# Causal linear attention, layer norms and a routed expert feed-forward network

A Trainium2 kernel in raw Bass, and a series of changes to it. Each change is traced through the code, then its result is given.

The kernel takes the sequence in 16 blocks of 256 rows for two batches and writes its engine programs by hand: PE multiplies, ACT copies and activates, DVE and Pool do elementwise work, and SP moves rows. While the experts of one block run, the attention steps of the next block are interleaved from `STEPS`; the first block uses `FIRST_STEPS`. `state` keeps five slots of running key-value sums: `su` adds through slots 1 to 4, `with_state` reads slots 0 to 3, and `carry` brings slot 4 back to slot 0. Counters such as `att_done` and `state_ready` rise by a fixed amount per block, and `reach` turns a block and an offset into a wait value. `settle` makes DVE or Pool wait for the completion of its own instruction.

## The inputs

The reference program's inputs, by name, type and shape:

~~~text
L0_attn_hidden_states: float32 [2, 4096, 256]
L0_attn_Wq: float32 [256, 256]
L0_attn_Wk: float32 [256, 256]
L0_attn_Wv: float32 [256, 256]
L0_attn_Wo: float32 [256, 256]
L0_attn_norm_w: float32 [32]
L0_ffn_Wg: float32 [8, 256, 256]
L0_ffn_Wu: float32 [8, 256, 256]
L0_ffn_Wd: float32 [8, 256, 256]
L0_ffn_Wr: float32 [256, 8]
L0_ffn_temperature: float32 [1]
~~~

## The kernel

This version passes the check below. Parts that the changes do not touch are left out, as marked.

~~~python
import math
from contextlib import ExitStack
import concourse.bass as bass
from concourse import mybir
B, S, HID = 2, 4096, 256
H, D = 8, 32
E, INNER = 8, 256
P = 128
KT = HID // P
HG = H * D // P
HPG = H // HG
MT = INNER // P
ROWS = 256
BLOCKS = S // ROWS
TILES = B * ROWS // P
TOK = TILES * P
VA = D + 1
C = 64
PAIR = 2 * VA
LN_EPS = 1e-5
RMS_EPS = 1e-5
DENOM_EPS = 1.0
CENTER = 1.0 / math.e
LOWER = 0.5 - math.log(4.0 / 3.0)
UPPER = 0.5
TINY = 1e-8
STEPS = [
    [("xt", 0), ("xt", 1)],
    [],
    [("kv", 0), ("q", 0)],
    [],
    [("q", 1), ("kv", 1)],
    [("keep_x1",)],
    [("kt", 0), ("kt", 1)],
    [],
    [("su", 0), ("su", 1)],
    [],
    [("s", 0), ("s", 1)],
    [],
    [("o", 0), ("norm_stats", 0), ("o", 1)],
    [],
    [("norm_stats", 1)],
    [("norm_apply", 0)],
    [("ot", 0)],
    [("norm_apply", 1), ("carry",)],
    [("wo", 0), ("ot", 1)],
    [("ln2_stats", 0)],
    [("wo", 1), ("ln2_apply", 0)],
    [("ln2_add", 0), ("ln3_stats", 0), ("ln2_stats", 1)],
    [("ln2_apply", 1)],
    [("ln2_add", 1), ("ln3_stats", 1), ("ln3_apply", 0)],
    [],
    [("ln3_apply", 1)],
    [("ft", 0), ("ft", 1), ("ft_out", 0), ("ft_out", 1)],
    [],
]
FIRST_STEPS = [
    [("xt", 0), ("xt", 1)],
    [("kv", 0), ("q", 0)],
    [("q", 1), ("kt", 0)],
    [("su", 0), ("s", 0)],
    [("kv", 1)],
    [("o", 0), ("kt", 1)],
    [("su", 1)],
    [("s", 1), ("norm_stats", 0)],
    [],
    [("o", 1), ("norm_apply", 0)],
    [("ot", 0), ("norm_stats", 1)],
    [("wo", 0)],
    [("norm_apply", 1), ("carry",), ("ln2_stats", 0)],
    [("ot", 1)],
    [("ln2_apply", 0)],
# ... lines 73 to 82 left out
FIRST_WARM = {("kv", 0): 4, ("s", 0): 1, ("kv", 1): 2, ("s", 1): 3, ("o", 1): 4, ("ot", 0): 4, ("wo", 0): 5, ("ot", 1): 5,
              ("wo", 1): 4, ("ft", 0): 10, ("ft", 1): 14}
ROUTER = ("r",)
def psum_steps(steps):
    return [s for after in steps for s in after
            if s[0] in ("xt", "q", "kv", "kt", "s", "o", "su", "ot", "wo", "ft")] + [ROUTER]
PSUM_STEPS, FIRST_PSUM_STEPS = psum_steps(STEPS), psum_steps(FIRST_STEPS)
N_PSUM = len(PSUM_STEPS)
def build_program(nc, x, wq_t, wkv_t, wo_t, norm_w, wg, wu, wd, wr, temperature, out):
    f32, f32r = mybir.dt.float32, mybir.dt.float32r
    ALU, ACT, AX = mybir.AluOpType, mybir.ActivationFunctionType, mybir.AxisListType
    ctx = ExitStack()
    with ctx:
        def sb(name, shape, dt=f32):
            return ctx.enter_context(nc.sbuf_tensor(name, shape, dt))
        def sem(name):
            return ctx.enter_context(nc.semaphore(name))
# ... lines 100 to 102 left out
        wkv_hi, wkv_lo = sb("wkv_hi", [P, KT, 2 * HID], f32r), sb("wkv_lo", [P, KT, 2 * HID], f32r)
        wo_hi, wo_lo = sb("wo_hi", [P, HG, HID], f32r), sb("wo_lo", [P, HG, HID], f32r)
        wr_raw = sb("wr_raw", [P, KT, E])
        wr_hl = sb("wr_hl", [P, KT, 2 * E], f32r)
        wr_h0 = sb("wr_h0", [P, KT, 2 * E], f32r)
        nw = sb("nw", [P, HG])
        temp = sb("temp", [P, 1])
        half_inv_t = sb("half_inv_t", [P, 1])
        xs = sb("xs", [P, TILES, HID])
        rows = sb("rows", [P, TILES, HID])
        xt_hi, xt_lo = sb("xt_hi", [P, KT, TOK], f32r), sb("xt_lo", [P, KT, TOK], f32r)
        q_t = sb("q_t", [P, HG, TOK])
        k_sb = sb("k_sb", [P, TILES, H * D])
        v_sb = sb("v_sb", [P, TILES, H, VA])
        kz = sb("kz", [P, 2, HG, 2, 2 * P])
        shared = sb("shared", [P, TILES * HID])
        probs = [flat.rearrange("p (r b n c) -> p r b n c", r=2, b=2, c=C)
                 for flat in (rows[:, :, :].rearrange("p t n -> p (t n)"), shared[:, :])]
        o_n = shared[:, :].rearrange("p (a b h d) -> p a b h d", a=2, b=2, h=H)
        fin = shared[:, :].rearrange("p (t n) -> p t n", t=TILES)
        state = sb("state", [P, B, 5, HG, PAIR])
        o_sb0 = sb("o_sb0", [P, 2, H, VA])
        o_sq = sb("o_sq", [P, 2, H, VA])
        ot_hi, ot_lo = (xt[:, 0, :].rearrange("p (b n) -> p b n", b=B) for xt in (xt_hi, xt_lo))
        x1 = sb("x1", [P, TILES, HID])
        o_sb = [o_sb0[:, :, :, :], x1[:, :, :].rearrange("p t n -> p (t n)")[:, 0:2 * H * VA]
                .rearrange("p (b h v) -> p b h v", b=2, h=H)]
        ft_hi, ft_lo = sb("ft_hi", [P, KT, TOK], f32r), sb("ft_lo", [P, KT, TOK], f32r)
        h_hi, h_lo = sb("h_hi", [P, 2, MT, TOK], f32r), sb("h_lo", [P, 2, MT, TOK], f32r)
        NSTAGE = 6
        late = sb("late", [P, NSTAGE * 512])
        h_f = late[:, 0:1024].rearrange("p (m n) -> p m n", m=MT)
        acc = late[:, 1024:2048].rearrange("p (t n) -> p t n", t=TILES)
        x1_kept = late[:, 2048:3072].rearrange("p (t n) -> p t n", t=TILES)
        bn1, bn2, bn3, bn4 = (sb(f"bn{n}", [P, TILES, 6]) for n in (1, 2, 3, 4))
        mv1, mv2, mv3, mv4 = (sb(f"mv{n}", [P, TILES, 2]) for n in (1, 2, 3, 4))
        var1, var2, var3, var4 = (sb(f"var{n}", [P, TILES]) for n in (1, 2, 3, 4))
        rstd1, rstd2, rstd3, rstd4 = (sb(f"rstd{n}", [P, TILES]) for n in (1, 2, 3, 4))
        shift1, shift2, shift3, shift4 = (sb(f"shift{n}", [P, TILES]) for n in (1, 2, 3, 4))
        den2, ssq = sb("den2", [P, 2, H]), sb("ssq", [P, 2, H])
        rms_f = rms_in = sb("rms_in", [P, 2, 2, H])
        ident = sb("ident", [P, P])
        causal = sb("causal", [P, 1, C])
        odd_even = sb("odd_even", [P, 2])
        before = sb("before", [P, 1, E, E])
        minus_half, minus_one = sb("minus_half", [P, 2, H]), sb("minus_one", [P, TILES])
        euler = sb("euler", [P, TILES, E])
        rz = sb("rz", [P, TILES, 2, E])
        tanh = sb("tanh", [P, TILES, E])
        logit, inh = rz[:, :, 0, :], tanh
        off, neg_off, dist, zone = (sb(n, [P, TILES, E]) for n in ("off", "neg_off", "dist", "zone"))
        below = rz[:, :, 1, :]
        fallback, rank = (sb(n, [P, TILES, E]) for n in ("fallback", "rank"))
        expo = cube = off
        nearer, as_near = sb("nearer", [P, TILES, E, E]), sb("as_near", [P, TILES, E, E])
        diag = as_near[:, :, :, :].rearrange("p t a b -> p (t a b)")[:, 0:HPG * VA].rearrange("p (j v) -> p j v", j=HPG)
        kinds = sb("kinds", [P, 2, TILES, E])
        sums, guarded, chosen = (sb(n, [P, 2, TILES]) for n in ("sums", "guarded", "chosen"))
        route = sb("route", [P, TILES, E])
        def bank(name):
            return ctx.enter_context(nc.psum_tensor(name, [P, 512], f32))
        gate_ps = bank("gate_ps")
        up_ps = [bank(f"up_ps{m}") for m in range(MT)]
        down_ps = bank("down_ps")
        att_ps = ctx.enter_context(nc.psum_tensor("att_ps", [P, 4, 512], f32))
        def counter(name, per_block, before_first=0):
            return sem(name), per_block, before_first
        x_loaded = counter("x_loaded", 32)
        out_stored = counter("out_stored", 32, 32)
        att_done = counter("att_done", N_PSUM)
        xn_ready = counter("xn_ready", TILES)
        xt_hi_ready = counter("xt_hi_ready", KT)
        xt_ready = counter("xt_ready", KT)
        q_ready = counter("q_ready", HG)
        k_ready = counter("k_ready", 2)
        v_ready = counter("v_ready", 2)
# ... lines 179 to 186 left out
        state_ready = counter("state_ready", 2)
        state_carried = counter("state_carried", 1)
        ot_hi_ready = counter("ot_hi_ready", 2)
        ot_ready = counter("ot_ready", 2)
# ... lines 191 to 200 left out
        rz_copied = counter("rz_copied", 1)
        logit_ready = counter("logit_ready", 1)
        tanh_ready = counter("tanh_ready", 1)
        dist_ready = counter("dist_ready", 1)
        fallback_ready = counter("fallback_ready", 1)
        rank_ready = counter("rank_ready", 1)
        route_ready = counter("route_ready", 1)
# ... lines 208 to 230 left out
        def reach(eng, count, block, k):
            s, per_block, first = count
            base, offset = block
            value = offset * per_block + k + first
            if isinstance(base, int):
                if base * per_block + value > first:
                    eng.wait_ge(s, base * per_block + value)
            else:
                eng.wait_ge(s, base * per_block + value)
        READ_OUT = {ROUTER: (rz_copied, 1)}
        for n in range(KT):
            READ_OUT["xt", n] = (xt_ready, n + 1)
        for n in range(HG):
            READ_OUT["q", n] = (q_ready, n + 1)
        for p in range(2):
# ... lines 246 to 253 left out
        def psum_order(a):
            return FIRST_PSUM_STEPS if isinstance(a[0], int) and a[0] + a[1] == 0 else PSUM_STEPS
        def number_of(step, a):
            return psum_order(a).index(step)
        def att_half(step, a):
            n = number_of(step, a) % 2
            columns = {"q": 512, "kv": 512, "s": 512, "su": B * HG * PAIR, "o": B * HPG * VA}.get(step[0], 256)
            return att_ps[:, 2 * n, :] if step[0] == "q" else att_ps[:, 2 * n:2 * n + 2, 0:columns]
        def prob_of(p, a):
            return probs[0 if psum_order(a) is FIRST_PSUM_STEPS else p]
        def is_last(f):
            return isinstance(f[0], int) and sum(f) == BLOCKS - 1
        def down_banks(f):
            return [down_ps[:, :]] + ([att_ps[:, n, :] for n in range(4)] if is_last(f) else [])
        def down_bank(e, p, f):
            banks = down_banks(f)
            return banks[(2 * e + p) % len(banks)]
        def down_is_read(eng, d, f):
            if d < 2:
                reach(eng, down_copied, f, d + 1)
            else:
                reach(eng, down_read, f, d - 1)
        UNITS = 3 * E
        def unit_src(u):
            return (wg, wu, wd)[u % 3][u // 3, :, :].rearrange("(k p) n -> p k n", p=P)
        def stage(u):
            n = (u + 4) % NSTAGE
            return n, late[:, 512 * n:512 * n + 512].rearrange("p (k n) -> p k n", k=2)
# ... lines 282 to 284 left out
        ATT_W = 3
        def rows_of(dram, b, row):
            return dram[b, bass.ds(row, ROWS), :].rearrange("(c p) n -> p c n", p=P)
        def halves(ap):
            return ap.rearrange("p (a n) -> p a n", a=2)
        def tiles_of(tensor, b):
            return tensor[:, b:TILES:B, :]
        def out_add(engine, eng, p, f):
            ts = slice(2 * p, 2 * p + 2)
            reach(eng, x1_copied, f, 1)
            reach(eng, fin_ready, f, p + 1)
            engine.tensor_tensor(x1_kept[:, ts, :], x1_kept[:, ts, :], fin[:, ts, :], ALU.add).then_inc(out_ready[0], 1)
        block_scope = ctx.enter_context(nc.Block())
        @block_scope.sync
        def _(sp):
            def load_x(row):
                for b in range(B):
                    sp.dma_start(tiles_of(xs, b), rows_of(x, b, row)).then_inc(x_loaded[0], 16)
            def store_out(block, row):
                for p in range(2):
                    reach(sp, out_ready, block, p + 1)
                    sp.dma_start(out[:, bass.ds(row + p * P, P), :].rearrange("b p n -> p b n"),
                                 x1_kept[:, 2 * p:2 * p + 2, :]).then_inc(out_stored[0], 16)
# ... lines 308 to 331 left out
            def products(dst, pairs, before_low=None):
                terms = [(lhs, r_hi) for lhs_parts, (r_hi, _) in pairs for lhs in lhs_parts]
                low_terms = [(l_hi, r_lo) for (l_hi, _), (_, r_lo) in pairs]
                for n, (lhs, rhs) in enumerate(terms + low_terms):
                    if n == len(terms) and before_low:
                        before_low()
                    last = nc.tensor.matmul(dst, lhs, rhs, start=n == 0, stop=n == len(terms + low_terms) - 1)
                return last
            def with_state(p, dst, b, x, i):
                half, tok, c = slice(64 * x, 64 * x + 64), (2 * p + b) * P + C * i, b * HPG * VA + x * PAIR
                for g in range(HG):
                    last = nc.tensor.matmul(dst[C * g:C * g + C, i, c:c + PAIR], q_t[half, g, tok:tok + C],
                                            state[half, b, 2 * p + i, g, :], start=b == 0 and x == i, stop=b == B - 1 and x != i)
                return last
# ... lines 346 to 358 left out
            def o_other(p, dst, a):
                reach(pe, o_own_done, a, p + 1)
                pe.sem_inc(quarters_begun, 1)
                for b in range(B):
                    for x in range(2):
                        last = with_state(p, dst, b, x, 1 - x)
                return last
            def warm(count):
                for _ in range(count):
                    nc.tensor.matmul(gate_ps[:, 0:P], ident[:, :], ident[:, :], start=True, stop=True)
# ... lines 369 to 478 left out
            def up(e, m, f):
                c = slice(m * P, m * P + P)
                def into(dst, n):
                    return products(dst[:, :], [((w_hi[:, 3 * e + n, k, c], w_lo[:, 3 * e + n, k, c]),
                                                 (ft_hi[:, k, :], ft_lo[:, k, :])) for k in range(KT)],
                                    before_low=lambda: reach(pe, ft_ready, f, 2))
                reach(pe, ft_hi_ready, f, 2)
                reach(pe, silu_ready, f, 2 * e + m)
                into(gate_ps, 0).then_inc(gate_done[0], 1)
                reach(pe, h_ready, f, 2 * e + m - 1)
                into(up_ps[m], 1).then_inc(up_done[0], 1)
# ... lines 490 to 505 left out
            def attention(n, a):
                for step in STEPS[n]:
                    att_step(step, a)
            def first_expert(a, f):
                attention(0, a)
                for m in range(MT):
                    up(1, m, f)
                    if m > 0:
                        attention(2 * m, a)
                    down(0, m, f)
                    attention(2 * m + 1, a)
            def rest(a, f):
                for e in range(2, E):
                    for m in range(MT):
                        up(e, m, f)
                        attention(4 * e - 4 + 2 * m, a)
                        down(e - 1, m, f)
                        attention(4 * e - 3 + 2 * m, a)
                up(0, 0, a)
                att_step(ROUTER, a)
                down(E - 1, 0, f)
                up(0, 1, a)
                down(E - 1, 1, f)
# ... lines 529 to 562 left out
        def _(act):
            def copy(dst, src):
                return nc.scalar.activation(dst, src, ACT.Copy)
            def ln_apply(n, k, a, dst, src, tiles, shift, rstd):
                reach(act, rstd_ready[n - 1], a, k)
                for t in tiles:
                    last = nc.scalar.activation(dst[:, t, :], src[:, t, :], ACT.Identity, bias=shift[:, t:t + 1],
                                                scale=rstd[:, t:t + 1])
                return last
            def normalise_x(a):
                for t in range(TILES):
                    ln_apply(1, 1, a, rows, xs, [t], shift1, rstd1).then_inc(xn_ready[0], 1)
            def normalise_out(p, f):
                ln_apply(4, p + 1, f, fin, fin, range(2 * p, 2 * p + 2), shift4, rstd4).then_inc(fin_ready[0], 1)
            def att_step(step, a):
                kind = step[0]
                if step in PSUM_STEPS and kind not in ("s", "su", "ft"):
                    reach(act, att_done, a, number_of(step, a) + 1)
                    src = att_half(step, a)
                if kind == "xt":
# ... lines 583 to 585 left out
                elif kind == "kv":
                    ts = slice(2 * step[1], 2 * step[1] + 2)
                    copy(k_sb[:, ts, :], src[:, :, 0:HID]).then_inc(k_ready[0], 1)
                    copy(v_sb[:, ts, :, 0:D], src[:, :, HID:2 * HID].rearrange("p b (h d) -> p b h d", h=H))\
                        .then_inc(v_ready[0], 1)
                elif kind == "kt":
                    for j in range(2):
                        last = nc.scalar.activation(kz[:, step[1], :, j, :], src, ACT.Copy, scale=odd_even[:, j:j + 1])
                    last.then_inc(kz_ready[0], 1)
                elif kind == "o":
                    p = step[1]
                    reach(act, on_ready, a, p - 1)
                    for i in range(2):
                        last = copy(o_sb[p][:, :, i * HPG:i * HPG + HPG, :],
                                    src[:, i, :].rearrange("p (b j v) -> p b j v", b=B, j=HPG))
                    last.then_inc(o_copied[0], 1)
                    reach(act, rms_in_ready, a, p)
                    reach(act, o_copied, a, p + 1)
                    nc.scalar.activation(o_sq[:, :, :, :], o_sb[p], ACT.Square).then_inc(o_squared[0], 1)
                elif kind == "ot":
                    copy(ot_hi, src).then_inc(ot_hi_ready[0], 1)
                elif kind == "wo":
                    p = step[1]
                    copy(rows[:, 2 * p:2 * p + 2, :], src)\
                        .then_inc(wo_copied[0], 1)
                elif kind == "ft_out":
                    p = step[1]
                    reach(act, att_done, a, number_of(("ft", p), a) + 1)
                    reach(act, up_done, a, 0)
                    copy(ft_hi[:, :, p * 2 * P:(p + 1) * 2 * P], att_half(("ft", p), a))\
                        .then_inc(ft_hi_ready[0], 1)
                elif kind == "ln2_apply":
                    p = step[1]
                    ln_apply(2, p + 1, a, rows, rows, range(2 * p, 2 * p + 2), shift2, rstd2).then_inc(ln2_applied[0], 1)
                elif kind == "ln3_apply":
                    p = step[1]
                    ln_apply(3, p + 1, a, rows, x1, range(2 * p, 2 * p + 2), shift3, rstd3).then_inc(x1n_ready[0], 1)
                elif kind == "r":
                    reach(act, fallback_ready, a, 0)
                    copy(rz[:, :, :, :], src[:, 0, 0:TILES * 2 * E].rearrange("p (t a e) -> p t a e", t=TILES, a=2))\
                        .then_inc(rz_copied[0], 1)
            def router_tanh(a):
                reach(act, logit_ready, a, 1)
                reach(act, fallback_ready, a, 0)
                nc.scalar.activation(tanh[:, :, :], logit, ACT.Tanh, scale=half_inv_t[:, 0:1])\
                    .then_inc(tanh_ready[0], 1)
            def keep_x1(f):
                reach(act, x1_ready, f, 2)
                reach(act, out_stored, f, 0)
                copy(x1_kept[:, :, :], x1[:, :, :]).then_inc(x1_copied[0], 1)
            def silu(e, m, f):
                reach(act, gate_done, f, 2 * e + m + 1)
                reach(act, h_lo_ready, f, 2 * e + m - 1)
                nc.scalar.activation(h_f[:, m, :], gate_ps[:, :], ACT.Silu).then_inc(silu_ready[0], 1)
            def copy_down(p, f):
                reach(act, down_read, f, 0)
                reach(act, down_done, f, p + 1)
                copy(acc[:, 2 * p:2 * p + 2, :], halves(down_bank(0, p, f))).then_inc(down_copied[0], 1)
            def high(e, m, f):
                reach(act, h_ready, f, 2 * e + m + 1)
                reach(act, down_done, f, 2 * e - 2)
                copy(h_hi[:, e % 2, m, :], h_f[:, m, :]).then_inc(h_hi_ready[0], 1)
            def attention(n, a, f=None):
                for step in STEPS[n]:
                    if step[0] == "keep_x1":
                        if f is not None:
                            keep_x1(f)
                    else:
                        att_step(step, a)
            def high_of_unit(u):
                n, raw = stage(u)
                act.wait_ge(stage_loaded[n], 16 * ((u // NSTAGE) + 1))
                copy(w_hi[:, u, :, :], raw).then_inc(w_hi_ready, 1)
            def first_expert(a, f, done):
# ... lines 660 to 677 left out
            def rest(a, f, more=True):
# ... lines 679 to 691 left out
                high(0, 1, a)
            act.wait_ge(att_w_loaded[0], 16)
            copy(wq_hi[:, :, :], wq_raw).then_inc(w_hi_ready, 1)
            normalise_x((0, 0))
            act.wait_ge(att_w_loaded[1], 16)
            copy(wkv_hi[:, :, :], wkv_raw).then_inc(w_hi_ready, 1)
            for step in FIRST_STEPS[0]:
                att_step(step, (0, 0))
            act.wait_ge(wo_scaled, 1)
            copy(wo_hi[:, :, :], wo_raw).then_inc(w_hi_ready, 1)
            act.wait_ge(small_loaded, 48)
            copy(wr_hl[:, :, 0:E], wr_raw[:, :, :])
            copy(wr_h0[:, :, 0:E], wr_raw[:, :, :])
            nc.scalar.activation(wr_h0[:, :, E:2 * E], wr_raw[:, :, :], ACT.Copy, scale=0.0).then_inc(wr_hi_ready, 1)
            for n, steps in enumerate(FIRST_STEPS):
                if n > 0:
                    for step in steps:
                        att_step(step, (0, 0))
                high_of_unit(n)
            act.wait_ge(temp_ready, 1)
            act.wait_ge(w_ready, ATT_W + UNITS - 2)
            silu(0, 0, (0, 0))
            att_step(ROUTER, (0, 0))
# ... lines 715 to 719 left out
            first_expert((1, 0), (0, 0), None)
            with act.Fori(1, BLOCKS - 1) as i:
                rest((i, 0), (i, -1))
                first_expert((i, 1), (i, 0), (i, -1))
# ... lines 724 to 737 left out
        def _(dve):
            def settle(ins):
                ins.then_inc(dve_own, 1)
                dve.wait_ge(dve_own, 1).then_inc(dve_own, -1)
            def low(dst, src, high_part):
                return nc.vector.tensor_tensor(dst, src, high_part.bitcast(f32), ALU.subtract)
            def ln_stats(n, src, tiles, bn, mv):
                for t in tiles:
                    last = nc.vector.bn_stats(bn[:, t, :], src[:, t, :])
                settle(last)
                for t in tiles:
                    last = nc.vector.bn_aggr(mv[:, t, :], bn[:, t, :])
                last.then_inc(moments_ready[n - 1][0], 1)
            def x_stats(a):
                reach(dve, x_loaded, a, 32)
                ln_stats(1, xs, range(TILES), bn1, mv1)
            def att_step(step, a):
                kind = step[0]
                if kind == "xt":
                    k = step[1]
                    reach(dve, xt_hi_ready, a, k + 1)
                    low(halves(xt_lo[:, k, :]), att_half(step, a), halves(xt_hi[:, k, :])).then_inc(xt_ready[0], 1)
                elif kind == "s":
                    reach(dve, att_done, a, number_of(step, a) + 1)
                    each = [P, 2, 4 * HG, C]
                    nc.vector.tensor_tensor(prob_of(step[1], a).rearrange("p r b n c -> p r (b n) c"),
                                            att_half(step, a).rearrange("p r (n c) -> p r n c", c=C),
                                            causal[:, :, :].unsqueeze(1).broadcast_to(each), ALU.mult)\
                        .then_inc(prob_ready[0], 1)
                elif kind == "su":
                    n = 2 * step[1]
                    reach(dve, att_done, a, number_of(step, a) + 1)
                    reach(dve, state_carried, a, 0)
                    reach(dve, state_ready, a, step[1])
                    for i in range(2):
                        added = att_half(step, a)[:, i, :].rearrange("p (b g y v) -> p b g y v", b=B, g=HG, y=2)
                        for j in range(HPG):
                            x, y = divmod(j, 2)
                            rows_j = slice(D * j, D * j + D)
                            before_i, after_i = (state[rows_j, :, m, :, y * VA:(y + 1) * VA] for m in (n + i, n + i + 1))
                            last = nc.vector.tensor_tensor(after_i, before_i, added[rows_j, :, :, y, :], ALU.add)
                        if i == 0:
                            settle(last)
                    last.then_inc(state_ready[0], 1)
                elif kind == "norm_stats":
                    p = step[1]
                    reach(dve, o_squared, a, p + 1)
                    nc.vector.tensor_scalar(den2[:, :, :], o_sq[:, :, :, D], DENOM_EPS ** 2, RMS_EPS, ALU.max, ALU.mult)
                    settle(nc.vector.tensor_reduce(ssq[:, :, :], o_sq[:, :, :, 0:D], AX.X, ALU.add))
                    nc.vector.scalar_tensor_tensor(rms_in[:, p, :, :], ssq[:, :, :], 1.0 / D, den2[:, :, :], ALU.mult, ALU.add)\
                        .then_inc(rms_in_ready[0], 1)
                elif kind == "norm_apply":
                    p = step[1]
                    reach(dve, rms_ready, a, p + 1)
                    nc.vector.tensor_tensor(o_n[:, p, :, :, :], o_sb[p][:, :, :, 0:D],
                                            rms_f[:, p, :, :].unsqueeze(3).broadcast_to([P, B, H, D]), ALU.mult)\
                        .then_inc(on_ready[0], 1)
                elif kind == "ot":
                    p = step[1]
                    reach(dve, ot_hi_ready, a, p + 1)
                    low(ot_lo, att_half(step, a), ot_hi).then_inc(ot_ready[0], 1)
# ... lines 799 to 802 left out
                elif kind == "ln2_add":
# ... lines 804 to 806 left out
                    reach(dve, x1_copied, a, 0)
                    nc.vector.tensor_tensor(x1[:, ts, :], rows[:, ts, :], xs[:, ts, :], ALU.add).then_inc(x1_ready[0], 1)
                elif kind == "ln3_stats":
                    p = step[1]
# ... lines 811 to 818 left out
            def hidden(e, m, f):
                reach(dve, silu_ready, f, 2 * e + m + 1)
                reach(dve, up_done, f, 2 * e + m + 1)
                nc.vector.tensor_tensor(h_f[:, m, :], h_f[:, m, :], up_ps[m][:, :], ALU.mult).then_inc(h_ready[0], 1)
            def low_hidden(e, m, f):
                reach(dve, h_hi_ready, f, 2 * e + m + 1)
                low(h_lo[:, e % 2, m, :], h_f[:, m, :], h_hi[:, e % 2, m, :]).then_inc(h_lo_ready[0], 1)
            def scale_first(p, f):
                reach(dve, route_ready, f, 1)
                reach(dve, down_copied, f, p + 1)
                for t in range(2 * p, 2 * p + 2):
                    last = nc.vector.tensor_scalar(acc[:, t, :], acc[:, t, :], route[:, t, 0:1], None, ALU.mult)
                last.then_inc(acc_scaled[0], 1)
            def add_down(e, p, f):
                if e == 1:
                    reach(dve, acc_scaled, f, p + 1)
                if e == E - 1 and is_last(f):
                    reach(dve, down_read, f, 2 * (e - 2) + p + 1)
                reach(dve, down_done, f, 2 * e + p + 1)
                for n in range(2):
                    t, src = 2 * p + n, down_bank(e, p, f)[:, n * HID:(n + 1) * HID]
                    dst = fin if e == E - 1 else acc
                    last = nc.vector.scalar_tensor_tensor(dst[:, t, :], src, route[:, t, e:e + 1], acc[:, t, :],
                                                          ALU.mult, ALU.add)
                last.then_inc(down_read[0], 1)
            def out_stats(p, f):
                reach(dve, down_read, f, 2 * (E - 2) + p + 1)
                ln_stats(4, fin, range(2 * p, 2 * p + 2), bn4, mv4)
            def route_rank(a):
                shape = [P, TILES, E, E]
                mine, other = (dist[:, :, :].unsqueeze(n).broadcast_to(shape) for n in (3, 2))
                reach(dve, dist_ready, a, 1)
                nc.vector.tensor_tensor(nearer[:, :, :, :], other, mine, ALU.is_lt)
                settle(nc.vector.tensor_tensor(as_near[:, :, :, :], other, mine, ALU.is_equal))
                settle(nc.vector.tensor_tensor(as_near[:, :, :, :], as_near[:, :, :, :],
                                               before[:, :, :, :].broadcast_to(shape), ALU.mult))
                settle(nc.vector.tensor_tensor(nearer[:, :, :, :], nearer[:, :, :, :], as_near[:, :, :, :], ALU.add))
                nc.vector.tensor_reduce(rank[:, :, :], nearer[:, :, :, :], AX.X, ALU.add).then_inc(rank_ready[0], 1)
            def route_weights(a):
                per_expert = [P, 2, TILES, E]
                reach(dve, rank_ready, a, 1)
                reach(dve, fallback_ready, a, 1)
                settle(nc.vector.tensor_tensor(cube[:, :, :], fallback[:, :, :], fallback[:, :, :], ALU.mult))
                nc.vector.scalar_tensor_tensor(kinds[:, 1, :, :], rank[:, :, :], 2.0, fallback[:, :, :], ALU.is_lt, ALU.mult)
                settle(nc.vector.tensor_tensor(cube[:, :, :], cube[:, :, :], fallback[:, :, :], ALU.mult))
                settle(nc.vector.tensor_tensor(kinds[:, 0, :, :], cube[:, :, :], zone[:, :, :], ALU.mult))
                settle(nc.vector.tensor_reduce(sums[:, :, :], kinds[:, :, :, :], AX.X, ALU.add))
                nc.vector.tensor_scalar(chosen[:, 0, :], sums[:, 0, :], TINY, None, ALU.is_ge)
                nc.vector.tensor_scalar(chosen[:, 1, :], sums[:, 0, :], TINY, None, ALU.is_lt)
                settle(nc.vector.tensor_scalar(guarded[:, :, :], sums[:, :, :], TINY, None, ALU.max))
                settle(nc.vector.reciprocal(guarded[:, :, :], guarded[:, :, :]))
                settle(nc.vector.tensor_tensor(guarded[:, :, :], guarded[:, :, :], chosen[:, :, :], ALU.mult))
                settle(nc.vector.tensor_tensor(kinds[:, :, :, :], kinds[:, :, :, :],
                                               guarded[:, :, :].unsqueeze(3).broadcast_to(per_expert), ALU.mult))
                nc.vector.tensor_tensor(route[:, :, :], kinds[:, 0, :, :], kinds[:, 1, :, :], ALU.add)\
                    .then_inc(route_ready[0], 1)
            def attention(n, a):
                for step in STEPS[n]:
                    att_step(step, a)
            LAG = 2
            def low_of_unit(u):
                dve.wait_ge(w_hi_ready, ATT_W + u + 1)
                low(w_lo[:, u, :, :], stage(u)[1], w_hi[:, u, :, :]).then_inc(w_ready, 1)
            x_stats((0, 0))
            nc.vector.memset(state[:, :, :, :, :], 0.0)
            settle(nc.vector.memset(v_sb[:, :, :, D:VA], 1.0))
            dve.wait_ge(w_hi_ready, 1)
# ... lines 886 to 898 left out
            low(wr_hl[:, :, E:2 * E], wr_raw[:, :, :], wr_hl[:, :, 0:E]).then_inc(wr_ready, 1)
            settle(nc.vector.reciprocal(half_inv_t[:, :], temp[:, :]))
            nc.vector.tensor_scalar(half_inv_t[:, :], half_inv_t[:, :], 0.5, None, ALU.mult).then_inc(temp_ready, 1)
            dve.wait_ge(const_ready, 1)
            def first_expert(a, f, done):
# ... lines 904 to 972 left out
        def _(pool):
            def settle(ins):
                ins.then_inc(pool_own, 1)
                pool.wait_ge(pool_own, 1).then_inc(pool_own, -1)
            def inverse_root(n, k, tiles, a, mv, var, rstd, shift):
                reach(pool, moments_ready[n - 1], a, k)
                nc.gpsimd.tensor_tensor(shift[:, tiles], mv[:, tiles, 0], minus_one[:, tiles], ALU.mult)
                settle(nc.gpsimd.tensor_scalar(var[:, tiles], mv[:, tiles, 1], LN_EPS, None, ALU.add))
                settle(nc.gpsimd.tensor_tensor(rstd[:, tiles], var[:, tiles], minus_half[:, 0, tiles], ALU.pow))
                nc.gpsimd.tensor_tensor(shift[:, tiles], shift[:, tiles], rstd[:, tiles], ALU.mult)\
                    .then_inc(rstd_ready[n - 1][0], 1)
            def x_root(a):
                inverse_root(1, 1, slice(0, TILES), a, mv1, var1, rstd1, shift1)
            def out_root(f):
                for p in range(2):
                    inverse_root(4, p + 1, slice(2 * p, 2 * p + 2), f, mv4, var4, rstd4, shift4)
            def att_step(step, a):
                kind = step[0]
                if kind == "ln2_stats":
                    p = step[1]
                    inverse_root(2, p + 1, slice(2 * p, 2 * p + 2), a, mv2, var2, rstd2, shift2)
                elif kind == "ln3_stats":
                    p = step[1]
                    inverse_root(3, p + 1, slice(2 * p, 2 * p + 2), a, mv3, var3, rstd3, shift3)
                elif kind == "carry":
                    reach(pool, att_done, a, number_of(("o", 0), a) + 1)
                    reach(pool, state_ready, a, 2)
                    carried, to = (state[:, :, m, :, :].rearrange("p b g v -> p b (g v)") for m in (4, 0))
                    nc.gpsimd.tensor_tensor(to, carried, v_sb[:, 0, 0:1, D:VA].broadcast_to([P, B, HG * PAIR]), ALU.mult)\
                        .then_inc(state_carried[0], 1)
                elif kind == "norm_stats":
                    p = step[1]
                    reach(pool, rms_in_ready, a, p + 1)
                    nc.gpsimd.tensor_tensor(rms_f[:, p, :, :], rms_in[:, p, :, :], minus_half[:, :, :], ALU.pow)\
                        .then_inc(rms_ready[0], 1)
            def router_logit(a):
                reach(pool, rz_copied, a, 1)
                nc.gpsimd.tensor_tensor(logit, rz[:, :, 0, :], rz[:, :, 1, :], ALU.add).then_inc(logit_ready[0], 1)
            def routing(a):
                reach(pool, tanh_ready, a, 1)
                settle(nc.gpsimd.tensor_tensor(inh[:, :, :], tanh[:, :, :],
                                               minus_one[:, :].unsqueeze(2).broadcast_to([P, TILES, E]), ALU.subtract))
                settle(nc.gpsimd.tensor_scalar(inh[:, :, :], inh[:, :, :], 0.5, None, ALU.mult))
                settle(nc.gpsimd.tensor_scalar(off[:, :, :], inh[:, :, :], CENTER, None, ALU.subtract))
                nc.gpsimd.tensor_scalar(neg_off[:, :, :], off[:, :, :], -1.0, 0.0, ALU.mult, ALU.max)
                settle(nc.gpsimd.tensor_scalar(off[:, :, :], off[:, :, :], 0.0, None, ALU.max))
                reach(pool, route_ready, a, 0)
                nc.gpsimd.tensor_tensor(dist[:, :, :], off[:, :, :], neg_off[:, :, :], ALU.add).then_inc(dist_ready[0], 1)
                nc.gpsimd.tensor_scalar(below, inh[:, :, :], UPPER, None, ALU.is_le)
                settle(nc.gpsimd.tensor_scalar(zone[:, :, :], inh[:, :, :], LOWER, None, ALU.is_ge))
                nc.gpsimd.tensor_tensor(zone[:, :, :], zone[:, :, :], below, ALU.mult)
                settle(nc.gpsimd.tensor_scalar(expo[:, :, :], dist[:, :, :], -1.0 / 0.3, None, ALU.mult))
                nc.gpsimd.tensor_tensor(fallback[:, :, :], euler[:, :, :], expo[:, :, :], ALU.pow)\
                    .then_inc(fallback_ready[0], 1)
            def attention(n, a):
                for step in STEPS[n]:
                    att_step(step, a)
            nc.gpsimd.memset(ident[:, :], 0.0)
            nc.gpsimd.memset(causal[:, :, :], 1.0)
            nc.gpsimd.memset(diag[:, :, :], 1.0)
            nc.gpsimd.memset(before[:, :, :, :], 1.0)
            nc.gpsimd.memset(minus_half[:, :, :], -0.5)
            nc.gpsimd.memset(minus_one[:, :], -1.0)
            settle(nc.gpsimd.memset(euler[:, :, :], math.e))
            nc.gpsimd.affine_select(out=ident[:, :], in_=ident[:, :], compare_op=ALU.not_equal, fill=1.0,
                                    base=0, pattern=[[-1, P]], channel_multiplier=1)
            settle(nc.gpsimd.affine_select(out=causal[:, 0, :], in_=causal[:, 0, :], compare_op=ALU.is_ge, fill=0.0,
                                           base=C, pattern=[[1, C]], channel_multiplier=-1))
            nc.gpsimd.affine_select(out=causal[0:C, 0, :], in_=causal[0:C, 0, :], compare_op=ALU.is_ge, fill=0.0,
                                    base=0, pattern=[[1, C]], channel_multiplier=-1)
            nc.gpsimd.affine_select(out=before[:, 0, :, :], in_=before[:, 0, :, :], compare_op=ALU.is_ge, fill=0.0,
                                    base=-1, pattern=[[1, E], [-1, E]], channel_multiplier=0)
            settle(nc.gpsimd.affine_select(out=diag[:, :, :], in_=diag[:, :, :], compare_op=ALU.is_ge, fill=0.0,
                                           base=0, pattern=[[-D, HPG], [0, VA]], channel_multiplier=1))
            settle(nc.gpsimd.affine_select(out=diag[:, :, :], in_=diag[:, :, :], compare_op=ALU.is_ge, fill=0.0,
                                           base=D - 1, pattern=[[D, HPG], [0, VA]], channel_multiplier=-1))
            nc.gpsimd.tensor_tensor(odd_even[:, :], diag[:, 0:2, 0], diag[:, 2:4, 0], ALU.add).then_inc(const_ready, 1)
            x_root((0, 0))
            for steps in FIRST_STEPS:
# ... lines 1052 to 1077 left out
def kernel(L0_attn_hidden_states, L0_attn_Wq, L0_attn_Wk, L0_attn_Wv, L0_attn_Wo, L0_attn_norm_w,
# ... lines 1079 to 1083 left out
    layouts = {
# ... lines 1085 to 1088 left out
        "norm_w": np.tile(L0_attn_norm_w, H).reshape(HG, P).T,
# ... lines 1090 to 1097 left out
    for name, a in layouts.items():
        a = np.ascontiguousarray(a)
        arrays[f"in_{name}"] = a
        args.append(nc.dram_tensor(f"in_{name}", a.shape, _mybir.dt.from_np(a.dtype), kind="ExternalInput").ap())
    args.append(nc.dram_tensor("out_rows", (B, S, HID), _mybir.dt.float32, kind="ExternalOutput").ap())
# ... lines 1103 to 1106 left out
~~~

## The check

Each version is built for the chip and then run in the instruction-level simulator with its race detector on. The run must end, and the outputs must be finite and agree with the reference within bounds. A version can fail by a data race (a PSUM bank conflict among them), a semaphore race, a deadlock, NaN or inf, wrong values, a read of memory that it has not written, or a refusal by the build. The simulator fills memory that was never written with NaN and refuses most reads of bytes that still belong to an earlier tile.

## Change 1, to the kernel above

~~~diff
--- before.py
+++ after.py
@@ -767,14 +767,13 @@
                 elif kind == "su":
                     n = 2 * step[1]
                     reach(dve, att_done, a, number_of(step, a) + 1)
-                    reach(dve, state_carried, a, 0)
                     reach(dve, state_ready, a, step[1])
                     for i in range(2):
                         added = att_half(step, a)[:, i, :].rearrange("p (b g y v) -> p b g y v", b=B, g=HG, y=2)
                         for j in range(HPG):
                             x, y = divmod(j, 2)
                             rows_j = slice(D * j, D * j + D)
-                            before_i, after_i = (state[rows_j, :, m, :, y * VA:(y + 1) * VA] for m in (n + i, n + i + 1))
+                            before_i, after_i = (state[rows_j, :, m % 4, :, y * VA:(y + 1) * VA] for m in (n + i, n + i + 1))
                             last = nc.vector.tensor_tensor(after_i, before_i, added[rows_j, :, :, y, :], ALU.add)
                         if i == 0:
                             settle(last)
~~~

The change drops DVE's wait on `state_carried` in the `su` step and indexes `state` with `m % 4`, so the block's last sum goes to slot 0. Two things are to be checked: whether slot 0 keeps the block's incoming state until every `with_state` matmul has read it, and whether Pool's `carry`, which copies slot 4 to slot 0, leaves the correct sum there.

`su` runs with `n` = 0 and 2, so its four pairs of `before_i` and `after_i` are slots 0→1, 1→2, 2→3 and 3→0. `with_state` reads `state[half, b, 2 * p + i, g, :]`, so the products of `("o", 0)` need slots 0 and 1. In `PSUM_STEPS`, `("su", 1)` is number 9 and `("o", 0)` is number 12. DVE now waits for `att_done` 10 and `state_ready` 1, and neither holds its write of slot 0 back for those products. In the first block `("o", 0)` is number 9 and `("su", 1)` is number 11, so there the wait for 12 follows the reads.

With targets 1, 2, 3 and 0, slot 4 keeps the 0.0 of `nc.vector.memset(state[:, :, :, :, :], 0.0)`. Pool's `carry` waits for `state_ready` 2, which `("su", 1)` posts with the block's sum in slot 0. It then writes slot 4 times the ones column, 0.0 × 1.0, into slot 0.

The first block's `carry` already erases the sum this way. Later blocks start without the rows before them, and the output is wrong.

Verdict: it gives wrong values.

Result: the version gave wrong values.

~~~text
output 0 (2, 4096, 256): relative error 7.561e-01 (under 2e-2 is asked for); farthest at (1, 1909, 132): -2.414557456970215 for 6.109622955322266
~~~

## Change 2, to the kernel above

~~~diff
--- before.py
+++ after.py
@@ -151,7 +151,7 @@
         tanh = sb("tanh", [P, TILES, E])
         logit, inh = rz[:, :, 0, :], tanh
         off, neg_off, dist, zone = (sb(n, [P, TILES, E]) for n in ("off", "neg_off", "dist", "zone"))
-        below = rz[:, :, 1, :]
+        below = neg_off
         fallback, rank = (sb(n, [P, TILES, E]) for n in ("fallback", "rank"))
         expo = cube = off
         nearer, as_near = sb("nearer", [P, TILES, E, E]), sb("as_near", [P, TILES, E, E])
@@ -621,7 +621,7 @@
                     p = step[1]
                     ln_apply(3, p + 1, a, rows, x1, range(2 * p, 2 * p + 2), shift3, rstd3).then_inc(x1n_ready[0], 1)
                 elif kind == "r":
-                    reach(act, fallback_ready, a, 0)
+                    reach(act, logit_ready, a, 0)
                     copy(rz[:, :, :, :], src[:, 0, 0:TILES * 2 * E].rearrange("p (t a e) -> p t a e", t=TILES, a=2))\
                         .then_inc(rz_copied[0], 1)
             def router_tanh(a):
@@ -1018,9 +1018,9 @@
                 settle(nc.gpsimd.tensor_scalar(off[:, :, :], off[:, :, :], 0.0, None, ALU.max))
                 reach(pool, route_ready, a, 0)
                 nc.gpsimd.tensor_tensor(dist[:, :, :], off[:, :, :], neg_off[:, :, :], ALU.add).then_inc(dist_ready[0], 1)
-                nc.gpsimd.tensor_scalar(below, inh[:, :, :], UPPER, None, ALU.is_le)
+                nc.gpsimd.tensor_scalar(below[:, :, :], inh[:, :, :], UPPER, None, ALU.is_le)
                 settle(nc.gpsimd.tensor_scalar(zone[:, :, :], inh[:, :, :], LOWER, None, ALU.is_ge))
-                nc.gpsimd.tensor_tensor(zone[:, :, :], zone[:, :, :], below, ALU.mult)
+                nc.gpsimd.tensor_tensor(zone[:, :, :], zone[:, :, :], below[:, :, :], ALU.mult)
                 settle(nc.gpsimd.tensor_scalar(expo[:, :, :], dist[:, :, :], -1.0 / 0.3, None, ALU.mult))
                 nc.gpsimd.tensor_tensor(fallback[:, :, :], euler[:, :, :], expo[:, :, :], ALU.pow)\
                     .then_inc(fallback_ready[0], 1)
~~~

The change places `below` in `neg_off` instead of in `rz`, and makes ACT's copy into `rz` wait on `logit_ready` instead of `fallback_ready`. Two things are to be checked: whether the `dist` addition has read `neg_off` before `below` overwrites it, and whether every reader of the previous block's `rz`, `router_tanh` included, has finished when the new copy starts.

In `routing`, the add into `dist[:, :, :]` reads `neg_off[:, :, :]`. The next Pool instruction, `nc.gpsimd.tensor_scalar(below[:, :, :], inh[:, :, :], UPPER, None, ALU.is_le)`, now writes those same 32 elements per partition. The last `settle` ahead of the pair is on the `ALU.max` into `off`, one instruction before the add. The add posts `dist_ready`, but Pool goes to the next line without waiting for it. The write of `neg_off` is therefore not synchronised with the read, which is a data race for the detector. By the Trainium skill's GPSIMD page a core starts an instruction after finishing its share of the previous one, and both touch its own 16 partitions, so a chip would not be harmed.

The copy's wait `reach(act, logit_ready, a, 0)` counts one post per earlier block, so `router_logit` has read both halves of `rz`. `router_tanh` starts only after that post, so this wait does not cover its read. That does not decide: block 0 has no earlier reader of `rz`, and its `routing` already races.

Verdict: it fails with a data race.

Result: the version failed with a data race.

~~~text
RaceCondition: Single-core race (core 0)
WRITE(neg_off) without proper synchronization with prior op READ(neg_off) which is Pool instruction #53, but this WRITE is only synchronized with Pool instructions through #52.
Prior Instruction I-4631 :  PL TensorTensor out=[dt.float32@dist_set:[[32, 128], [1, 32]]] in=[dt.float32@off_set:[[32, 128], [1, 32]], dt.float32@neg_off_set:[[32, 128], [1, 32]]] op=AluOpType.add  update:S[dist_ready]++1
Current Instruction I-4632 :  PL TensorScalarPtr out=[dt.float32@neg_off_set:[[32, 128], [1, 32]]] in=[dt.float32@tanh_set:[[32, 128], [1, 32]], 0.5] op0=AluOpType.is_le reverse0=False op1=AluOpType.bypass reverse1=False apply_transpose=False is_tensor_scalar_addr=False is_scalar_tensor_tensor=False is_tensor_tensor_scan=False negate_second_output=False 
~~~

## Change 3, to the kernel above

~~~diff
--- before.py
+++ after.py
@@ -997,9 +997,7 @@
                 elif kind == "carry":
                     reach(pool, att_done, a, number_of(("o", 0), a) + 1)
                     reach(pool, state_ready, a, 2)
-                    carried, to = (state[:, :, m, :, :].rearrange("p b g v -> p b (g v)") for m in (4, 0))
-                    nc.gpsimd.tensor_tensor(to, carried, v_sb[:, 0, 0:1, D:VA].broadcast_to([P, B, HG * PAIR]), ALU.mult)\
-                        .then_inc(state_carried[0], 1)
+                    nc.gpsimd.tensor_copy(state[:, :, 0, :, :], state[:, :, 4, :, :]).then_inc(state_carried[0], 1)
                 elif kind == "norm_stats":
                     p = step[1]
                     reach(pool, rms_in_ready, a, p + 1)
~~~

The change replaces Pool's `carry` multiplication by the ones column of `v_sb` with a `tensor_copy` from slot 4 to slot 0 of `state`. Two things are to be checked: whether the two unflattened `state` views pair the same elements and give the same values as the product, and whether the `att_done` and `state_ready` waits cover all the accesses that the copy must follow.

`state` is `[P, B, 5, HG, PAIR]`, or 128 × 2 × 5 × 2 × 66. Both `state[:, :, 0, :, :]` and `state[:, :, 4, :, :]` are 128 × 2 × 2 × 66; per batch they are the first and the last 132 of 660 elements, disjoint and in the same order that `"p b g v -> p b (g v)"` flattened. The dropped factor is column `D` of `v_sb`, set by `nc.vector.memset(v_sb[:, :, :, D:VA], 1.0)`, while ACT's `kv` copy fills only `0:D`. A product with 1.0 and an fp32 copy give the same values.

Slot 0 is read by `su` 0 on DVE and by the `with_state` products of `("o", 0)`; those of `("o", 1)` read slots 2 and 3. Pool waits for `att_done` through `("o", 0)`, count 13 in `STEPS` and 10 in the first block. `state_ready` 2 is posted by the last addition of `su` 1, which writes slot 4. The copy still posts `state_carried` once per block, which the next block's `reach(dve, state_carried, a, 0)` counts. The product had these same waits and this same post, so the accesses of both slots stay ordered as before.

Verdict: it passes the check.

Result: the version passed the check.
